# A change to a kernel

A Trainium2 kernel in raw Bass. Each change is traced through the code before it is run; then its result is given, and at the end why.

## The inputs

From the reference program:

~~~python
kernel_name = 'mk_flamingo_gated_d2_seqx_r8_8bfa4c'
~~~

The reference program's inputs, by name, type and shape:

~~~text
x: float32 [4, 256, 256]
ctx_512: float32 [4, 256, 64]
g_xattn: float32 [2]
g_ffn: float32 [2]
L0_xattn_W_k: float32 [64, 64]
L0_xattn_b_k: float32 [64]
L0_xattn_ln_gamma: float32 [256]
L0_xattn_ln_beta: float32 [256]
L0_ffn_gate_w: float32 [1024, 256]
L0_ffn_gate_b: float32 [1024]
L0_ffn_val_w: float32 [1024, 256]
L0_ffn_val_b: float32 [1024]
L0_ffn_out_w: float32 [256, 1024]
L0_ffn_out_b: float32 [256]
L1_xattn_Wq: float32 [2048, 256]
L1_xattn_w_kc_q: float32 [16, 128, 192]
L1_xattn_w_kc_kv: float32 [16, 128, 64]
L1_xattn_W_qr: float32 [16, 192, 64]
L1_xattn_W_kr: float32 [16, 64, 64]
L1_xattn_Wo: float32 [256, 2048]
L1_ffn_gating_w: float32 [256, 8]
L1_ffn_w1: float32 [8, 256, 1024]
L1_ffn_b1: float32 [8, 1024]
L1_ffn_w2: float32 [8, 1024, 256]
L1_ffn_b2: float32 [8, 256]
~~~

## The kernel

This version passes the check below. Parts that the changes do not touch are left out, as marked.

~~~python
from contextlib import ExitStack
import numpy as np
import concourse.bass as bass
from concourse import mybir
ALU = mybir.AluOpType
ACT = mybir.ActivationFunctionType
AX = mybir.AxisListType
F32 = mybir.dt.float32
F16 = mybir.dt.float16
BF16 = mybir.dt.bfloat16
U32 = mybir.dt.uint32
P = 128
B, S, D = 4, 256, 256
T = B * S
NT = T // P
TPB = S // P
KC = D // P
DC = 64
FH = 4 * D
NH, HK, DCQ = 16, 128, 192
HALF = DCQ // 2
G = 4
NG = NH // G
QT = G * HALF // P
NGB = B * NG
NHB = B * NH
NE, TOPK, EH = 8, 2, 1024
MH = EH // P
CAP = -(-T * TOPK * 5 // (NE * 4))
SLOTS = NE * CAP
W3 = CAP - 2 * P
RW = 2 * D + 2 * (1 + NE)
WS = 64.0
MAGIC = 12582912.0
PASSES = ((0, 0), (0, 1), (1, 0))
TURN = (0, 2, 1, 3)
def program(nc, A, out):
    ctx = ExitStack()
    with ctx:
        def sb(name, shape, dt=F32):
            return ctx.enter_context(nc.sbuf_tensor(name, shape, dt))
        def sem(name):
            return ctx.enter_context(nc.semaphore(name))
        def carve(arena, kb):
            at = [0]
            def take(shape, dt=F32):
                n = int(np.prod(shape)) * (4 if dt in (F32, U32) else 2) // 4
                a = arena[:, at[0]:at[0] + n]
                at[0] += n
                assert at[0] <= kb * 256, (at[0], kb)
                if dt != F32:
                    a = a.bitcast(dt)
                if len(shape) == 2:
                    a = a.rearrange("p (a b) -> p a b", a=shape[0])
                if len(shape) == 3:
                    a = a.rearrange("p (a b c) -> p a b c", a=shape[0], b=shape[1])
                return a
            return take
        psum = ctx.enter_context(nc.psum_tensor("psum", [P, 8 * 512], F32))
# ... lines 60 to 63 left out
        identf = sb("identf", [P, P])
        ident16 = sb("ident16", [P, P], F16)
        identb = sb("identb", [P, P], BF16)
        onesf = sb("onesf", [P, P])
# ... lines 68 to 80 left out
        yt_f = lp([KC, T])
        yth = yt_f[:, 0, :].bitcast(F16).rearrange("p (a b) -> p a b", a=KC)
        ytl = yt_f[:, 1, :].bitcast(F16).rearrange("p (a b) -> p a b", a=KC)
        m1 = [lp([KC, 2, NH * HALF], F16) for _ in range(2)]
        zq = lp([NH * D])
        zp = zq[:, 0:NG * 2 * 2 * P].rearrange("p (a b) -> p a b", a=NG * 2)
        nn = [lp([NH // 2, D], F16) for _ in range(2)]
        tabs = lp([2 * QT * 2 * S])
        cosq, sinq = [tabs[:, i * 2 * QT * S:(i + 1) * 2 * QT * S].rearrange("p (a b) -> p a b", a=QT) for i in range(2)]
        kvt = [lp([T], F16) for _ in range(2)]
        kvr = [lp([NT, DC], F16) for _ in range(2)]
        lw = sb("lw", [P, 34 * 256])
        se = sb("se", [P, 69 * 256])
# ... lines 94 to 125 left out
        rope = w2([QT, 512])
        qz = [w2([2, 512], F16) for _ in range(2)]
        e_sb = w2([2, 512])
        at = [w2([2, 512], F16) for _ in range(2)]
        cxn = w2([512])
        ct = [w2([512], F16) for _ in range(2)]
        kvdup = raw.rearrange("p a b -> p (a b)").rearrange("p (t j d) -> p t j d", t=NT, j=2)
        nmax = sb("nmax", [P, 2, TPB])
        esum = sb("esum", [P, 2, TPB, G])
        rsum = sb("rsum", [P, 2, TPB, G])
        kcos = sb("kcos", [P, TPB, DC])
        ksin = sb("ksin", [P, TPB, DC])
        s1 = carve(se, 69)
        r1 = s1([28 * 256])
        r2 = s1([20 * 256])
        gb_b = s1([FH])
        vb_b = s1([FH])
        ob_b = s1([D])
        gtern = s1([KC, FH], BF16)
        vtern = s1([KC, FH], BF16)
        otern = s1([FH // P, D], BF16)
        wraw = [r1[:, 2048 * i:2048 * (i + 1)] for i in range(3)]
        wq = zq.rearrange("p (a b) -> p a b", a=NH)
        kcq = tabs.rearrange("p (a b) -> p a b", a=NH)
        zl = r1[:, 0:4096].rearrange("p (a b) -> p a b", a=NG * 2 * 4)
        zr = r1[:, 4096:4096 + NG * 3 * P].rearrange("p (a b) -> p a b", a=NG)
        woT = r2[:, 0:4096].rearrange("p (a b) -> p a b", a=NH)
        kckv = r2[:, 4096:5120].rearrange("p (a b) -> p a b", a=NH)
        wabs = sb("wabs", [P, 3])
        gw = sb("gw", [P, 3])
        thr = sb("thr", [P, 3])
        nthr = sb("nthr", [P, 3])
        am = sb("am", [P, NT])
        qs = sb("qs", [P, NT])
        sgs = sb("sgs", [P, NT])
        svs = sb("svs", [P, NT])
        am2 = sb("am2", [P, NT])
        qs2 = sb("qs2", [P, NT])
        sos = sb("sos", [P, NT])
        s3 = carve(se, 69)
        eraw = s3([2, KC * EH])
        we = [[s3([2, KC * EH], F16) for _ in range(2)] for _ in range(2)]
        b2b = s3([NE, D])
        rows_w = s3([NT * RW // 2])
        rows = rows_w.bitcast(F16).rearrange("p (t c) -> p t c", t=NT)
        rows_u = rows_w.bitcast(U32).rearrange("p (t c) -> p t c", t=NT)
        rows_tok = rows_u[:, :, D]
        rows_wt = rows_w.rearrange("p (t c) -> p t c", t=NT)[:, :, D + 1:D + 1 + NE]
        yt4 = s3([KC, S])
        w3 = carve(lw, 34)
        slots_w = w3([3 * RW // 2])
        slots = slots_w.bitcast(F16).rearrange("p (i c) -> p i c", i=3)
        slots_u = slots_w.bitcast(U32).rearrange("p (i c) -> p i c", i=3)
        slots_tok = slots_u[:, :, D]
        slots_wt = slots_w.rearrange("p (i c) -> p i c", i=3)[:, :, D + 1:D + 1 + NE]
        bufT = w3([2, KC * CAP], F16)
        hs = [w3([MH, CAP], F16) for _ in range(2)]
        hr = w3([2, CAP])
        oe = w3([6, D])
        b2c = zq[:, NG * 2 * 2 * P:NG * 2 * 2 * P + NE * P].rearrange("p (e c) -> p e c", e=NE)
        b1s = sb("b1s", [P, NE * MH])
        b1w = sb("b1w", [P, NE * MH])
        gwt = sb("gwt", [P, KC, NE])
        trib = sb("trib", [P, P], BF16)
        onesb = sb("onesb", [P, P], BF16)
        iota8 = sb("iota8", [P, NE])
        spare = sb("spare", [P, 1])
        mx = sb("mx", [P, NT])
        el = sb("el", [P, NT, NE])
        es = sb("es", [P, NT])
        gates = sb("gates", [P, NT, NE])
        v8 = sb("v8", [P, NT, 8])
        i8 = sb("i8", [P, NT, 8], U32)
        idf = sb("idf", [P, NT, TOPK])
        oh = sb("oh", [P, NT, TOPK, NE])
        ohs = sb("ohs", [P, NT, NE], BF16)
        pr = sb("pr", [P, NT, TOPK, NE])
        pos = sb("pos", [P, NT, TOPK])
        val = sb("val", [P, NT, TOPK])
        base = sb("base", [P, NT, TOPK])
        sl = sb("sl", [P, NT, TOPK])
        sl2 = sb("sl2", [P, NT, TOPK])
        scat = sb("scat", [P, NT * TOPK], U32)
        wsel = sb("wsel", [P, NT, TOPK, NE])
        tokid = sb("tokid", [P, NT], U32)
        wslot = sb("wslot", [P, NE, 3])
        tslot = sb("tslot", [P, NE, 3], U32)
        thalf = sb("thalf", [P, NE])
        side = sb("side", [P, 1])
        ws = sb("ws", [P, NT])
        wn = sb("wn", [P, NT, TOPK])
        buf_d = nc.dram_tensor("dispatch", (SLOTS + P, RW // 2), U32).ap()
        x_v = A["x"].rearrange("b (h p) d -> p (b h) d", p=P)
        out_v = out[0:T, :].rearrange("(t p) d -> p t d", p=P)
        d_x, d_c, d_k, d_w, d_gb = sem("d_x"), sem("d_c"), sem("d_k"), sem("d_w"), sem("d_gb")
        d_n, d_m, d_z, d_t = sem("d_n"), sem("d_m"), sem("d_z"), sem("d_t")
        d_e, d_b, d_zero, d_scat, d_slot = sem("d_e"), sem("d_b"), sem("d_zero"), sem("d_scat"), sem("d_slot")
        d_add, d_out = [sem(f"d_add{i}") for i in range(6)], sem("d_out")
        c_dve, c_pool, c_act = sem("c_dve"), sem("c_pool"), sem("c_act")
        s_init = sem("s_init")
        s_stat, s_rstd, s_upd = sem("s_stat"), sem("s_rstd"), sem("s_upd")
        s_tanh = sem("s_tanh")
        p_kvT, a_kvT, p_kv, v_kv = sem("p_kvT"), sem("a_kvT"), sem("p_kv"), sem("v_kv")
        v_y0, p_yT0, a_yT0, p_oT, a_oT = sem("v_y0"), sem("p_yT0"), sem("a_yT0"), sem("p_oT"), sem("a_oT")
        p_sim, v_sst, g_srs, v_z, g_z, v_nm0, a_exp0 = (sem("p_sim"), sem("v_sst"), sem("g_srs"), sem("v_z"),
                                                       sem("g_z"), sem("v_nm0"), sem("a_exp0"))
        a_abs, p_abs, v_tern = sem("a_abs"), sem("p_abs"), sem("v_tern")
        v_q, p_qT, a_qT, p_gv, v_gv, a_silu = sem("v_q"), sem("p_qT"), sem("a_qT"), sem("p_gv"), sem("v_gv"), sem("a_silu")
        g_u, v_hq, p_hT, a_hT, p_fo, v_fo = sem("g_u"), sem("v_hq"), sem("p_hT"), sem("a_hT"), sem("p_fo"), sem("v_fo")
        v_qs2, a_rnd = sem("v_qs2"), sem("a_rnd")
        p_set, a_raws, a_set, g_set = sem("p_set"), sem("a_raws"), sem("a_set"), sem("g_set")
        v_y2, p_yT2, a_yT2, v_yT2 = sem("v_y2"), sem("p_yT2"), sem("a_yT2"), sem("v_yT2")
        v_kr, p_kr, a_kr, v_krl = sem("v_kr"), sem("p_kr"), sem("a_kr"), sem("v_krl")
        p_qb, v_t1, v_t2, g_rope = sem("p_qb"), sem("v_t1"), sem("v_t2"), sem("g_rope")
        p_qz, a_qz, v_qz = sem("p_qz"), sem("a_qz"), sem("v_qz")
        p_sc, v_max, a_exp, p_at, a_at, v_at, p_cx = (sem("p_sc"), sem("v_max"), sem("a_exp"), sem("p_at"),
                                                     sem("a_at"), sem("v_at"), sem("p_cx"))
        v_norm, p_ct, a_ct, v_ct, p_out = sem("v_norm"), sem("p_ct"), sem("a_ct"), sem("v_ct"), sem("p_out")
        v_y3, g_row, p_yT3, a_yT3, p_lg = sem("v_y3"), sem("g_row"), sem("p_yT3"), sem("a_yT3"), sem("p_lg")
        v_el, a_el, v_oh, p_pos, v_idx, v_meta = sem("v_el"), sem("a_el"), sem("v_oh"), sem("p_pos"), sem("v_idx"), sem("v_meta")
        a_we, v_we = sem("a_we"), sem("v_we")
        p_bT, a_bT, v_bT = sem("p_bT"), sem("a_bT"), sem("v_bT")
        p_h, a_h, v_h, g_h, p_oe, v_oe = sem("p_h"), sem("a_h"), sem("v_h"), sem("g_h"), sem("p_oe"), sem("v_oe")
        UD = 5 * FH // 8
        NCONST = 16 * 15
        KB = 3 * NG + NH // 2
        NSET = KB + 8
        def unit(u):
            if u >= 3 * NG:
                return bank[4 + u % 4][:, 0:D], st_sb[:, u % 2, 0:D], [n[:, u - 3 * NG, :] for n in nn]
            g, r = u // 3, u % 3
            bk, st = bank[4 + u % 4], st_sb[:, u % 2, :]
            if r < KC:
                bk, st = [x.rearrange("p (a b) -> p a b", a=2) for x in (bk, st)]
                return bk, st, [m[:, r, :, g * G * HALF:g * G * HALF + 2 * P] for m in m1]
            bk, st = [x.rearrange("p (a b c) -> p a b c", a=KC, b=2) for x in (bk, st)]
            return bk, st, [m[:, :, :, g * G * HALF + 2 * P:(g + 1) * G * HALF] for m in m1]
        def tiles_at(n):
            g, h = n // G, n % G
            return [c for c in {2: [QT * (g + 2)], 3: [QT * (g + 2) + 1, QT * (g + 2) + 2]}.get(h, []) if c < QT * NGB]
        def routed(n, at):
            return [n // NH - 1] if n >= NH and n % NH == at else []
        def tile_bank(c):
            return bank[(0, 1, 0)[c % QT]]
        def pair_of(b):
            return slice(TPB * b, TPB * b + TPB)
        block = ctx.enter_context(nc.Block())
        @block.sync
        def _(sp):
            for h in range(2):
                sp.dma_start(x_sb[:, 4 * h:4 * h + 4, :], x_v[:, 4 * h:4 * h + 4, :]).then_inc(d_x, 16)
            sp.dma_start(wraw[0].rearrange("p (a b) -> p a b", a=KC),
                         A["gate_wT"].rearrange("(a p) n -> p a n", p=P)).then_inc(d_w, 16)
            sp.wait_ge(d_w, 16)
            sp.dma_start(wraw[1].rearrange("p (a b) -> p a b", a=KC),
                         A["val_wT"].rearrange("(a p) n -> p a n", p=P)).then_inc(d_w, 16)
            sp.wait_ge(d_w, 32)
            sp.dma_start(wraw[2].rearrange("p (a b) -> p a b", a=FH // P),
                         A["out_wT"].rearrange("(a p) n -> p a n", p=P)).then_inc(d_w, 16)
            for dst, name in ((gb_b, "gate_b"), (vb_b, "val_b"), (ob_b, "out_b")):
                sp.dma_start(dst, A[name].partition_broadcast(P)).then_inc(d_gb, 16)
            sp.dma_start(wq, A["Wq"].rearrange("(h k) n -> k h n", k=P)).then_inc(d_m, 16)
            sp.dma_start(kcq, A["w_kc_q"].rearrange("h k n -> k h n")).then_inc(d_m, 16)
            sp.dma_start(woT, A["WoT"].rearrange("(h k) n -> k h n", k=P)).then_inc(d_n, 16)
            sp.dma_start(kckv, A["w_kc_kv"].rearrange("h k n -> k h n")).then_inc(d_n, 16)
            sp.wait_ge(v_tern, 3)
            sp.wait_ge(a_abs, 3)
            sp.dma_start(zl, A["ZL"].rearrange("a k n -> k a n")).then_inc(d_z, 16)
            sp.dma_start(zr, A["ZR"].rearrange("a k n -> k a n")).then_inc(d_z, 16)
            for i in range(SLOTS // (2 * CAP)):
                sp.dma_start(buf_d[2 * CAP * i:2 * CAP * (i + 1), :], A["empty"]).then_inc(d_zero, 16)
            sp.wait_ge(p_set, KB)
            sp.dma_start(cosq, A["cosq"]).then_inc(d_t, 16)
            sp.dma_start(sinq, A["sinq"]).then_inc(d_t, 16)
            sp.wait_ge(p_set, NSET)
            sp.wait_ge(v_fo, NT)
            sp.dma_start(b2b, A["b2"].partition_broadcast(P)).then_inc(d_b, 16)
            for j in range(2):
                sp.dma_start(b2c[j * W3:(j + 1) * W3], A["b2"][:, j * P:(j + 1) * P].partition_broadcast(W3)).then_inc(d_b, 16)
            def weights(e):
                if e >= 1:
                    sp.wait_ge(v_we, 4 * e)
                sp.dma_start(eraw[:, 0, :].rearrange("p (a b) -> p a b", a=KC),
                             A["w1"][e].rearrange("(a p) n -> p a n", p=P)).then_inc(d_e, 16)
                sp.dma_start(eraw[:, 1, :].rearrange("p (a b) -> p a b", a=MH),
                             A["w2"][e].rearrange("(a p) n -> p a n", p=P)).then_inc(d_e, 16)
            def dispatched(e):
                if e == 0:
                    sp.wait_ge(d_scat, 16 * NT * TOPK)
                else:
                    sp.wait_ge(p_bT, 2 * e)
                    sp.wait_ge(v_meta, e)
                sp.dma_start(slots_u[:, 0:2, :], buf_d[e * CAP:e * CAP + 2 * P, :].rearrange("(a p) c -> p a c", p=P))\
                    .then_inc(d_slot, 16)
                sp.dma_start(slots_u[0:W3, 2, :], buf_d[e * CAP + 2 * P:(e + 1) * CAP, :]).then_inc(d_slot, 16)
                sp.dma_start(slots_u[W3:2 * W3, 2, D:D + 1 + NE], buf_d[e * CAP + 2 * P:(e + 1) * CAP, D:D + 1 + NE])\
                    .then_inc(d_slot, 16)
            weights(0)
            weights(1)
            for b in range(B):
                sp.wait_ge(s_upd, 2 * NT + b + 1)
                if b == B - 1:
                    dispatched(0)
                sp.dma_start(out_v[:, pair_of(b), :], x_sb[:, pair_of(b), :]).then_inc(d_out, 16)
            for e in range(NE):
                if e + 1 < NE:
                    dispatched(e + 1)
                if e + 2 < NE:
                    weights(e + 2)
            sp.wait_ge(d_out, 16 * B)
            for r in range(6):
                sp.wait_ge(d_add[r], 16 * NE // 2)
        @block.gpsimd
        def _(pool):
            chain = [0]
            def link(ins):
                chain[0] += 1
                ins.then_inc(c_pool, 1)
                pool.wait_ge(c_pool, chain[0])
            nc.gpsimd.memset(onesf[:, :], 1.0).then_inc(s_init, 1)
            nc.gpsimd.memset(onesb[:, :], 1.0).then_inc(s_init, 1)
            nc.gpsimd.memset(mhalf[:, :], -0.5).then_inc(s_init, 1)
            nc.gpsimd.memset(magic[:, :], MAGIC).then_inc(s_init, 1)
            pool.wait_ge(s_init, 4)
            def inv_std(a, b, stat, src, ve, dst, eps):
                link(nc.gpsimd.tensor_scalar(ve[:, a:b], src[:, a:b, 1], eps, None, ALU.add))
                nc.gpsimd.tensor_tensor(dst[:, a:b], ve[:, a:b], mhalf[:, a:b], ALU.pow).then_inc(stat, 1)
            pool.wait_ge(s_stat, 1)
            inv_std(0, NT, s_rstd, mv, vareps, rstd, 1e-5)
            for s in range(B + 1):
                if s < B:
                    pool.wait_ge(v_sst, s + 1)
                    inv_std(TPB * s, TPB * s + TPB, g_srs, mv2, ve2, rstd2, 1e-6)
                if s >= 1:
                    b = s - 1
                    pool.wait_ge(v_z, b + 1)
                    if b == 0:
                        pool.wait_ge(d_k, 96)
                    zz = z_sb[:, TPB * b:TPB * b + TPB, :]
                    link(nc.gpsimd.tensor_tensor(zz, zz, gab.unsqueeze(1).broadcast_to([P, TPB, D]), ALU.mult))
                    nc.gpsimd.tensor_tensor(zz, zz, beb.unsqueeze(1).broadcast_to([P, TPB, D]), ALU.add)\
                        .then_inc(g_z, 1)
            def set_low(u):
                pool.wait_ge(a_set, u + 1)
                _, src, dst = unit(u)
                nc.gpsimd.tensor_tensor(dst[1], src, dst[0], ALU.subtract).then_inc(g_set, 1)
            for u in range(KB // 2):
                set_low(u)
            pool.wait_ge(s_stat, 2)
            inv_std(0, NT, s_rstd, mv, vareps, rstd, 1e-5)
            for u in range(KB // 2, KB):
                set_low(u)
            def rows_std(b):
                pool.wait_ge(s_stat, 3 + b)
                inv_std(TPB * b, TPB * b + TPB, s_rstd, mv, vareps, rstd, 1e-5)
            for t in range(NT):
                pool.wait_ge(a_silu, t + 1)
# ... lines 383 to 389 left out
            def rotate(c):
                pool.wait_ge(v_t2, 2 * c + 2)
                pool.wait_ge(v_t1, c + 1)
                if c >= QT:
                    pool.wait_ge(p_qz, c // QT)
                nc.gpsimd.tensor_tensor(rope[:, c % QT, :], t1[:, c % 2, :], t2[:, c % 2, :], ALU.add)\
                    .then_inc(g_rope, 1)
            def route_std(b):
                pool.wait_ge(s_stat, 3 + B + b)
                inv_std(TPB * b, TPB * b + TPB, s_rstd, mv, vareps, rstd, 1e-5)
            def route_rows(b):
                for t in (TPB * b, TPB * b + 1):
                    pool.wait_ge(v_y3, t + 1)
                    link(nc.gpsimd.tensor_copy(rows[:, t, 0:D], y_sb[:, t, :]))
                    nc.gpsimd.tensor_tensor(rows[:, t, D:2 * D], y_sb[:, t, :], rows[:, t, 0:D], ALU.subtract)\
                        .then_inc(g_row, 1)
            def route_out(b):
                pool.wait_ge(v_idx, b + 1)
                pool.wait_ge(g_row, TPB * (b + 1))
                if b == 0:
                    pool.wait_ge(d_zero, 16 * (SLOTS // (2 * CAP)))
                for i in range(TPB * TOPK * b, TPB * TOPK * (b + 1)):
                    nc.gpsimd.indirect_dma_start(
                        out=buf_d[:, :], out_offset=bass.IndirectOffsetOnAxis(ap=scat[:, i:i + 1], axis=0),
                        in_=rows_u[:, i // TOPK, :], in_offset=None).then_inc(d_scat, 16)
            for c in range(2 * QT):
                rotate(c)
# ... lines 417 to 428 left out
            def add_rows(e, i):
                k = 3 * e + i
                pool.wait_ge(v_oe, k + 1)
                if k == 0:
                    pool.wait_ge(d_out, 16 * B)
                if i == 0 and e >= 1:
                    for r in range(3):
                        pool.wait_ge(d_add[(3 * (e - 1) + r) % 6], 16 * ((e - 1) // 2 + 1))
                rows_out, d = (out[:, :], D) if i < 2 else (out.rearrange("t (j c) -> (t j) c", j=2), P)
                nc.gpsimd.indirect_dma_start(
                    out=rows_out, out_offset=bass.IndirectOffsetOnAxis(ap=tslot[:, e, i:i + 1], axis=0),
                    in_=oe[:, k % 6, 0:d], in_offset=None, compute_op=ALU.add).then_inc(d_add[k % 6], 16)
            for e in range(NE):
# ... lines 442 to 452 left out
        def _(act):
            A_ = nc.scalar.activation
# ... lines 455 to 460 left out
            act.dma_start(identf[:, :], A["identf"]).then_inc(d_c, 16)
            act.dma_start(ident16[:, :], A["ident16"]).then_inc(d_c, 16)
            act.dma_start(identb[:, :], A["identb"]).then_inc(d_c, 16)
            act.dma_start(gx[:, :], A["g_xattn"].partition_broadcast(P)).then_inc(d_c, 16)
# ... lines 465 to 511 left out
            def key_side(u):
                act.wait_ge(p_set, KB + u + 1)
                A_(zp[:, u, :], bank[7][:, 0:2 * P], ACT.Copy)\
                    .then_inc(a_set, 1)
            for s in range(NT + 2):
                for t in ([0, 1] if s == 0 else [s + 1] if s + 1 < NT else []):
                    act.wait_ge(p_qT, t + 1)
                    if t >= 2:
# ... lines 520 to 543 left out
            def qz_high(g):
                act.wait_ge(p_qz, g + 1)
                if g >= 2:
                    act.wait_ge(p_sc, G * (g - 1))
                A_(qz[0][:, g % 2, :].rearrange("p (a b) -> p a b", a=2), qz_ps, ACT.Copy).then_inc(a_qz, 1)
            def exps(n):
                g, h = n // G, n % G
                act.wait_ge(v_max, n + 1)
                if n >= 2:
                    act.wait_ge(p_at, n - 1)
                if h == 0 and g >= 2:
                    act.wait_ge(v_norm, g - 1)
                for st in range(TPB):
                    A_(e_sb[:, n % 2, st * S:(st + 1) * S], bank[3 + n % 2][:, st * S:(st + 1) * S], ACT.Exp,
                       bias=nmax[:, n % 2, st:st + 1], accum_out=esum[:, g % 2, st, TURN[h]:TURN[h] + 1]).then_inc(a_exp, 1)
            def at_high(n):
                act.wait_ge(p_at, n + 1)
                if n >= 2:
                    act.wait_ge(p_cx, n - 1)
                A_(at[0][:, n % 2, :], bank[5][:, :], ACT.Copy).then_inc(a_at, 1)
            def ct_high(g):
                act.wait_ge(p_ct, g + 1)
                if g >= 1:
                    act.wait_ge(p_out, g)
                A_(ct[0], bank[2][:, :], ACT.Copy).then_inc(a_ct, 1)
            def split_high(k):
                e, q = k // 4, k % 4
                act.wait_ge(d_e, 32 * (e + 1))
                if e >= 2:
                    act.wait_ge(p_oe, 3 * (e - 1))
                A_(we[q // 2][0][:, e % 2, (q % 2) * EH:(q % 2 + 1) * EH],
                   eraw[:, q // 2, (q % 2) * EH:(q % 2 + 1) * EH], ACT.Copy, scale=WS).then_inc(a_we, 1)
            def route_turned(b):
                act.wait_ge(p_yT3, b + 1)
                if b >= 1:
                    act.wait_ge(p_lg, b)
                A_(yt4, bank[0][:, :].rearrange("p (a b) -> p a b", a=KC), ACT.Copy).then_inc(a_yT3, 1)
            def route_exp(b):
                act.wait_ge(v_el, b + 1)
                A_(el[:, pair_of(b), :], el[:, pair_of(b), :], ACT.Exp).then_inc(a_el, 1)
# ... lines 584 to 603 left out
            def rows_high(e):
                act.wait_ge(p_bT, 2 * e + 1)
                if e >= 1:
                    act.wait_ge(p_h, MH * e)
                A_(bufT[:, 0, :], bank[0][:, :].bitcast(F16)[:, 0:KC * CAP], ACT.Copy).then_inc(a_bT, 1)
            rows_high(0)
            for e in range(NE):
                for m in range(MH):
                    n = e * MH + m
                    act.wait_ge(p_h, n + 1)
                    if m == 0 and e >= 1:
                        act.wait_ge(p_oe, 3 * e)
                    A_(hs[0][:, m, :], bank[2 + n % 3][:, 0:CAP], ACT.Relu, bias=b1w[:, n:n + 1]).then_inc(a_h, 1)
                if e + 1 < NE:
                    rows_high(e + 1)
# ... lines 619 to 621 left out
        def _(dve):
            V = nc.vector
            chain = [0]
            def link(ins):
                chain[0] += 1
                ins.then_inc(c_dve, 1)
                dve.wait_ge(c_dve, chain[0])
            def normed(t, sig):
                V.tensor_scalar(y_sb[:, t, :], x_sb[:, t, :], mv[:, t, 0:1], rstd[:, t:t + 1],
                                ALU.subtract, ALU.mult).then_inc(sig, 1)
            def all_stats(k):
                for t in range(NT):
                    ins = V.bn_stats(stats[:, t, :], x_sb[:, t, :])
                link(ins)
                for t in range(NT):
                    ins = V.bn_aggr(mv[:, t, :], stats[:, t, :])
                ins.then_inc(s_stat, 1)
                dve.wait_ge(s_rstd, k)
# ... lines 640 to 647 left out
            def ternary(i, dst):
                if i == 0:
                    dve.wait_ge(p_abs, 1)
                    link(V.tensor_scalar(gw[:, :], bank[3][:, 0:3], 1.0 / (FH * D), 1e-5, ALU.mult, ALU.max))
                    V.tensor_scalar(thr[:, :], gw[:, :], 0.5, None, ALU.mult)
                    link(V.tensor_scalar(nthr[:, :], gw[:, :], -0.5, None, ALU.mult))
                link(V.tensor_scalar(dst, wraw[i], nthr[:, i:i + 1], None, ALU.is_lt))
                V.scalar_tensor_tensor(dst, wraw[i], thr[:, i:i + 1], dst, ALU.is_gt, ALU.subtract)\
                    .then_inc(v_tern, 1)
# ... lines 657 to 721 left out
            def stats_of(b):
                for t in (TPB * b, TPB * b + 1):
                    ins = V.bn_stats(stats[:, t, :], x_sb[:, t, :])
                link(ins)
                for t in (TPB * b, TPB * b + 1):
                    ins = V.bn_aggr(mv[:, t, :], stats[:, t, :])
                ins.then_inc(s_stat, 1)
            def norm_rows(b):
                dve.wait_ge(s_rstd, 3 + b)
                for t in (TPB * b, TPB * b + 1):
                    normed(t, v_y2)
# ... lines 733 to 797 left out
            def turn(c):
                dve.wait_ge(p_qb, c + 1)
                if c >= 2:
                    dve.wait_ge(g_rope, c - 1)
                r = tile_bank(c).rearrange("p (h s) -> p h s", h=2)
                sn = sinq[:, c % QT, :].rearrange("p (h s) -> p h s", h=2)
                o = t2[:, c % 2, :].rearrange("p (h s) -> p h s", h=2)
                V.tensor_tensor(o[:, 0, :], r[:, 1, :], sn[:, 0, :], ALU.mult).then_inc(v_t2, 1)
                V.tensor_tensor(o[:, 1, :], r[:, 0, :], sn[:, 1, :], ALU.mult).then_inc(v_t2, 1)
                V.tensor_tensor(t1[:, c % 2, :], tile_bank(c)[:, :], cosq[:, c % QT, :], ALU.mult).then_inc(v_t1, 1)
            def qz_low(g):
                dve.wait_ge(a_qz, g + 1)
                hi, lo = [q[:, g % 2, :].rearrange("p (a b) -> p a b", a=2) for q in qz]
                V.tensor_tensor(lo, qz_ps, hi, ALU.subtract).then_inc(v_qz, 1)
            def maxima(n):
                dve.wait_ge(p_sc, n + 1)
                if n >= 2:
                    dve.wait_ge(a_exp, TPB * (n - 1))
                V.tensor_reduce(nmax[:, n % 2, :], bank[3 + n % 2][:, :].rearrange("p (a b) -> p a b", a=TPB),
                                AX.X, ALU.max, negate=True).then_inc(v_max, 1)
            def at_low(n):
                dve.wait_ge(a_at, n + 1)
                V.tensor_tensor(at[1][:, n % 2, :], bank[5][:, :], at[0][:, n % 2, :], ALU.subtract).then_inc(v_at, 1)
            def norm(g):
                dve.wait_ge(a_exp, TPB * G * (g + 1))
                rs = rsum[:, g % 2].rearrange("p a b -> p (a b)")
                link(V.reciprocal(rs, esum[:, g % 2].rearrange("p a b -> p (a b)")))
                dve.wait_ge(p_cx, G * (g + 1))
                if g >= 1:
                    dve.wait_ge(p_ct, g)
                V.tensor_tensor(cxn.rearrange("p (a b) -> p a b", b=DC),
                                bank[6][:, :].rearrange("p (a b) -> p a b", b=DC),
                                rs.unsqueeze(2).broadcast_to([P, TPB * G, DC]), ALU.mult).then_inc(v_norm, 1)
            def ct_low(g):
                dve.wait_ge(a_ct, g + 1)
                V.tensor_tensor(ct[1], bank[2][:, :], ct[0], ALU.subtract).then_inc(v_ct, 1)
            def update(b):
                dve.wait_ge(p_out, NG * (b + 1))
                ts = slice(TPB * b, TPB * b + TPB)
                V.scalar_tensor_tensor(x_sb[:, ts, :], bank[7][:, :].rearrange("p (a b) -> p a b", a=TPB), tgx1[:, 0:1],
                                       x_sb[:, ts, :], ALU.mult, ALU.add).then_inc(s_upd, 1)
            def split_low(k):
                e, q = k // 4, k % 4
                part = slice((q % 2) * EH, (q % 2 + 1) * EH)
                dve.wait_ge(a_we, k + 1)
                V.scalar_tensor_tensor(we[q // 2][1][:, e % 2, part], eraw[:, q // 2, part], WS,
                                       we[q // 2][0][:, e % 2, part], ALU.mult, ALU.subtract).then_inc(v_we, 1)
            def route_stats(b):
                dve.wait_ge(s_upd, 2 * NT + b + 1)
                stats_of(b)
            def route_norm(b):
                dve.wait_ge(s_rstd, 3 + B + b)
                for t in (TPB * b, TPB * b + 1):
                    normed(t, v_y3)
            def route_logits(b):
                ts = pair_of(b)
                dve.wait_ge(p_lg, b + 1)
                lg = bank[0][:, 0:TPB * NE].rearrange("p (a b) -> p a b", a=TPB)
                link(V.tensor_reduce(mx[:, ts], lg, AX.X, ALU.max))
                V.tensor_tensor(el[:, ts, :], lg, mx[:, ts].unsqueeze(2).broadcast_to([P, TPB, NE]), ALU.subtract)\
                    .then_inc(v_el, 1)
# ... lines 859 to 889 left out
            def route_place(b):
# ... lines 891 to 897 left out
                link(V.tensor_reduce(pos[:, ts, :], pr[:, ts, :, :], AX.X, ALU.add))
                V.tensor_scalar(val[:, ts, :], pos[:, ts, :], float(CAP), None, ALU.is_lt)
                link(V.tensor_scalar(base[:, ts, :], idf[:, ts, :], float(CAP), None, ALU.mult))
                link(V.tensor_tensor(sl[:, ts, :], pos[:, ts, :], base[:, ts, :], ALU.add))
                link(V.scalar_tensor_tensor(sl2[:, ts, :], sl[:, ts, :], spare[:, 0:1], val[:, ts, :],
# ... lines 903 to 909 left out
                    qz_low(0)
            maxima(0)
            maxima(1)
            for n in range(NHB):
                g, h = n // G, n % G
                if n % 2 == 1 and n + 1 < NHB:
                    maxima(n + 1)
                at_low(n)
                if h == 0 and g >= 1:
                    norm(g - 1)
                if n % 2 == 1 and n + 2 < NHB:
                    maxima(n + 2)
                for c in tiles_at(n):
                    turn(c)
                if h == 1 and g + 1 < NGB:
                    qz_low(g + 1)
                if h == 2 and g >= 1:
                    ct_low(g - 1)
                if h == 3 and g >= 1 and g % NG == 0:
                    update(g // NG - 1)
                if n in (24, 28, 32, 36):
                    split_low((n - 24) // 4)
                for b in routed(n, 3):
                    route_stats(b)
                for b in routed(n, 4):
                    route_norm(b)
                for b in routed(n, 9):
                    route_logits(b)
                for b in routed(n, 11):
                    route_pick(b)
                for b in routed(n, 13):
                    route_place(b)
            norm(NGB - 1)
            ct_low(NGB - 1)
            update(B - 1)
            V.tensor_scalar(b1w[:, :], b1s[:, :], WS, None, ALU.mult)
            route_stats(B - 1)
            route_norm(B - 1)
            route_logits(B - 1)
            route_pick(B - 1)
            route_place(B - 1)
            dve.wait_ge(d_b, 48)
            def rows_low(e):
                dve.wait_ge(p_bT, 2 * e + 2)
                if e >= 1:
                    dve.wait_ge(p_h, MH * e)
                V.tensor_copy(bufT[:, 1, :], bank[1][:, :].bitcast(F16)[:, 0:KC * CAP]).then_inc(v_bT, 1)
            def slot_meta(e):
                dve.wait_ge(d_slot, 48 * (e + 1))
                V.tensor_copy(wslot[:, e, :], slots_wt[:, :, e])
                link(V.tensor_copy(thalf[:, e:e + 1], slots_tok[:, 2:3]))
                link(V.tensor_scalar(thalf[:, e:e + 1], thalf[:, e:e + 1], 2.0, side[:, 0:1], ALU.mult, ALU.add))
                V.tensor_copy(tslot[:, e, 2:3], thalf[:, e:e + 1])
                V.tensor_copy(tslot[:, e, 0:2], slots_tok[:, 0:2]).then_inc(v_meta, 1)
            rows_low(0)
            slot_meta(0)
            for e in range(NE):
                for m in range(MH):
                    n = e * MH + m
                    dve.wait_ge(a_h, n + 1)
                    if n >= 2:
                        dve.wait_ge(g_h, n - 1)
                    V.tensor_scalar(hr[:, n % 2, :], bank[2 + n % 3][:, 0:CAP], b1w[:, n:n + 1], 0.0, ALU.add, ALU.max)\
                        .then_inc(v_h, 1)
                if e + 1 < NE:
                    rows_low(e + 1)
                    slot_meta(e + 1)
                    for q in range(4):
                        split_low(4 * (e + 1) + q)
                for i in range(3):
                    k = 3 * e + i
                    d, bias = (D, b2b) if i < 2 else (P, b2c)
                    dve.wait_ge(p_oe, k + 1)
                    if k >= 6:
                        dve.wait_ge(d_add[k % 6], 16 * (k // 6))
                    link(V.scalar_tensor_tensor(oe[:, k % 6, 0:d], bank[5 + i][:, 0:d], 1.0 / (WS * WS), bias[:, e, :],
                                                ALU.mult, ALU.add))
                    V.tensor_scalar(oe[:, k % 6, 0:d], oe[:, k % 6, 0:d], wslot[:, e, i:i + 1], None, ALU.mult)\
                        .then_inc(v_oe, 1)
        @block.tensor
        def _(pe):
            M = nc.tensor.matmul
            TR = nc.tensor.transpose
            pe.wait_ge(d_k, 96)
            for i in range(2):
                M(bank[i][0:DC, :], wkT[0:DC, :], ctxT[0:DC, 512 * i:512 * i + 512], start=True, stop=True)\
                    .then_inc(p_kvT, 1)
            for t in range(NT):
                ins = M(bank[2][:, t * DC:(t + 1) * DC], ctxT[0:DC, t * P:(t + 1) * P], wkT[0:DC, :],
                        start=True, stop=True)
            ins.then_inc(p_kv, 1)
            pe.wait_ge(d_c, NCONST)
            for s in range(B + 1):
                if s < B:
                    pe.wait_ge(v_y0, TPB * (s + 1))
                    if s >= 2:
                        pe.wait_ge(a_yT0, s - 1)
                    for it in range(TPB):
                        for jc in range(KC):
                            ins = TR(bank[4 + s % 2][:, jc * S + it * P:jc * S + (it + 1) * P],
                                     y_sb[:, TPB * s + it, jc * P:(jc + 1) * P], identf[:, :])
                    ins.then_inc(p_yT0, 1)
# ... lines 1012 to 1036 left out
            for u in range(KB):
# ... lines 1038 to 1048 left out
                elif u % 3 < KC:
                    kc = u % 3
                    for hh in range(G):
                        h = u // 3 * G + hh
                        ins = M(bk.rearrange("p (a b) -> p a b", a=2)[:, :, hh * DC:(hh + 1) * DC],
                                wq[:, h, kc * P:(kc + 1) * P],
                                kcq[:, h, :].rearrange("p (a b) -> p a b", a=2)[:, :, 0:DC], start=True, stop=True)
                else:
                    for kc in range(KC):
                        for hh in range(G):
                            h, at32 = u // 3 * G + hh, 32 * (0, 2, 1, 3)[hh]
                            ins = M(bk.rearrange("p (a b c) -> p a b c", a=KC, b=2)[:, kc, :, at32:at32 + 32],
                                    wq[:, h, kc * P:(kc + 1) * P],
                                    kcq[:, h, :].rearrange("p (a b) -> p a b", a=2)[:, :, DC:HALF],
                                    start=True, stop=True)
                ins.then_inc(p_set, 1)
            def key_side(u):
                if u == 0:
                    pe.wait_ge(d_z, 32)
                pe.wait_ge(a_set, KB + u)
                g = u // 2
                for j in range(2):
                    M(bank[7][:, j * DC:(j + 1) * DC], zl[:, 4 * u + j, :], zr[:, g, j * DC:(j + 1) * DC],
                      start=True, stop=True)
                for j in range(2):
                    ins = M(bank[7][:, P:2 * P], zl[:, 4 * u + 2 + j, :], zr[:, g, (1 + j) * P:(2 + j) * P],
                            start=(j == 0), stop=(j == 1))
                ins.then_inc(p_set, 1)
            def turn_q(t):
                pe.wait_ge(v_q, t + 1)
                if t >= 1:
                    pe.wait_ge(a_qT, t)
                for kc in range(KC):
                    ins = TR(bank[0][:, 0:P].bitcast(BF16)[:, kc * P:(kc + 1) * P], q_sb[:, t, kc * P:(kc + 1) * P],
                             identb[:, :])
                ins.then_inc(p_qT, 1)
            for s in range(NT + 2):
# ... lines 1086 to 1090 left out
                if s < NT:
# ... lines 1092 to 1096 left out
                    for w, o in ((vtern, 3), (gtern, 1)):
                        for i in range(2):
                            for kc in range(KC):
                                ins = M(bank[o + i][:, :], qT[:, s % 2, kc * P:(kc + 1) * P],
                                        w[:, kc, 512 * i:512 * i + 512], start=(kc == 0), stop=(kc == KC - 1))
                    ins.then_inc(p_gv, 1)
                    if s + 1 < NT:
# ... lines 1104 to 1121 left out
            for b in range(B):
# ... lines 1123 to 1127 left out
                for it in range(TPB):
                    for kc in range(KC):
                        ins = TR(bank[b % 2][:, kc * S + it * P:kc * S + (it + 1) * P],
                                 y_sb[:, TPB * b + it, kc * P:(kc + 1) * P], identf[:, :])
                ins.then_inc(p_yT2, 1)
            pe.wait_ge(v_kr, 2)
# ... lines 1134 to 1138 left out
            def queries(c):
# ... lines 1140 to 1150 left out
                for half in range(2):
                    n = 0
                    for a, w in PASSES:
                        for kc in range(KC):
                            ins = M(tile_bank(c)[:, half * S:(half + 1) * S], m1[w][:, kc, half, col:col + P],
                                    (yth, ytl)[a][:, kc, b * S:(b + 1) * S], start=(n == 0), stop=(n == 5))
                            n += 1
                ins.then_inc(p_qb, 1)
# ... lines 1159 to 1203 left out
            def turn_scores(n):
                pe.wait_ge(a_exp, TPB * (n + 1))
                if n >= 1:
                    pe.wait_ge(v_at, n)
                for st in range(TPB):
                    for lt in range(TPB):
                        ins = TR(bank[5][:, lt * S + st * P:lt * S + (st + 1) * P],
                                 e_sb[:, n % 2, st * S + lt * P:st * S + (lt + 1) * P], identf[:, :])
                ins.then_inc(p_at, 1)
# ... lines 1213 to 1227 left out
            def turn_context(g):
                pe.wait_ge(v_norm, g + 1)
                pe.wait_ge(v_qz, min(g + 3, NGB))
                for st in range(TPB):
                    for pair in range(2):
                        ins = TR(bank[2][:, pair * S + st * P:pair * S + (st + 1) * P],
                                 cxn[:, st * S + pair * P:st * S + (pair + 1) * P], identf[:, :])
                ins.then_inc(p_ct, 1)
# ... lines 1236 to 1249 left out
            def route_turn(b):
                pe.wait_ge(v_y3, TPB * (b + 1))
                pe.wait_ge(v_t1, min(QT * (NG * (b + 1) + 3), QT * NGB))
                for it in range(TPB):
                    for kc in range(KC):
                        ins = TR(bank[0][:, kc * S + it * P:kc * S + (it + 1) * P],
                                 y_sb[:, TPB * b + it, kc * P:(kc + 1) * P], identf[:, :])
                ins.then_inc(p_yT3, 1)
            def route_logits(b):
                pe.wait_ge(a_yT3, b + 1)
                pe.wait_ge(v_t1, min(QT * (NG * (b + 1) + 4), QT * NGB))
                for t in range(TPB):
                    for kc in range(KC):
                        ins = M(bank[0][:, t * NE:(t + 1) * NE], yt4[:, kc, t * P:(t + 1) * P], gwt[:, kc, :],
                                start=(kc == 0), stop=(kc == KC - 1))
                ins.then_inc(p_lg, 1)
            def route_count(b):
                pe.wait_ge(v_oh, b + 1)
                pe.wait_ge(v_t1, min(QT * (NG * (b + 1) + 5), QT * NGB))
                oh2 = ohs[:, :, :].rearrange("p a b -> p (a b)")
                t0 = TPB * b
                M(bank[0][:, 0:TPB * NE], trib[:, :], oh2[:, t0 * NE:(t0 + TPB) * NE], start=True, stop=False,
                  skip_group_check=True)
                for j in range(t0):
                    M(bank[0][:, 0:TPB * NE], onesb[:, :], oh2[:, j * NE:(j + TPB) * NE], start=False, stop=False,
                      skip_group_check=True)
                M(bank[0][:, NE:2 * NE], onesb[:, :], oh2[:, 0:NE], start=False, stop=True,
                  skip_group_check=True).then_inc(p_pos, 1)
            for g in range(2):
                for c in range(QT * g, QT * g + QT):
                    queries(c)
                if g == 0:
                    latent(0)
            scores(0)
            for n in range(NHB):
                g, h = n // G, n % G
                if n % 2 == 1 and n + 1 < NHB:
                    scores((n + 1) // 2)
                turn_scores(n)
                if n >= 1:
                    context(n - 1)
                for b in routed(n, 6):
                    pe.wait_ge(a_yT3, b + 1)
                for b in routed(n, 10):
                    pe.wait_ge(v_el, b + 1)
                for b in routed(n, 14):
                    pe.wait_ge(v_idx, b + 1)
                for c in tiles_at(n):
                    queries(c)
                if h == 1 and g + 1 < NGB:
                    latent(g + 1)
                if h == 2 and g >= 1:
                    turn_context(g - 1)
                if h == 3 and g >= 1:
                    project(g - 1)
                for b in routed(n, 5):
                    route_turn(b)
                for b in routed(n, 8):
                    route_logits(b)
                for b in routed(n, 12):
                    route_count(b)
            context(NHB - 1)
            turn_context(NGB - 1)
            project(NGB - 1)
            route_turn(B - 1)
            route_logits(B - 1)
            route_count(B - 1)
            def turn_rows(e):
                pe.wait_ge(d_slot, 48 * (e + 1))
                if e == 0:
                    pe.wait_ge(v_idx, B)
                if e >= 1:
                    pe.wait_ge(a_bT, e)
                    pe.wait_ge(v_bT, e)
                for part in range(2):
                    o = bank[part][:, :].bitcast(F16)
                    for kc in range(KC):
                        for i in range(3):
                            w = min(P, CAP - P * i)
                            ins = TR(o[:, kc * CAP + i * P:kc * CAP + i * P + w],
                                     slots[0:w, i, part * D + kc * P:part * D + (kc + 1) * P], ident16[0:w, 0:w])
                    ins.then_inc(p_bT, 1)
            turn_rows(0)
            for e in range(NE):
                pe.wait_ge(a_bT, e + 1)
                pe.wait_ge(v_bT, e + 1)
                pe.wait_ge(v_we, 4 * (e + 1))
                for m in range(MH):
                    n = e * MH + m
                    if n >= 3:
                        pe.wait_ge(v_h, n - 2)
                    k = 0
                    for a, w in PASSES:
                        for kc in range(KC):
                            ins = M(bank[2 + n % 3][:, 0:CAP], we[0][w][:, e % 2, kc * EH + m * P:kc * EH + (m + 1) * P],
                                    bufT[:, a, kc * CAP:(kc + 1) * CAP], start=(k == 0), stop=(k == 5))
                            k += 1
                    ins.then_inc(p_h, 1)
                if e + 1 < NE:
                    turn_rows(e + 1)
                if e >= 1:
                    pe.wait_ge(v_oe, 3 * e)
                for i in range(2):
                    for m in range(MH):
                        if i == 0:
                            pe.wait_ge(g_h, e * MH + m + 1)
                        for k, (a, w) in enumerate(PASSES):
                            ins = M(bank[5 + i][:, 0:D], hs[a][:, m, i * P:(i + 1) * P],
                                    we[1][w][:, e % 2, m * D:(m + 1) * D],
                                    start=(m == 0 and k == 0), stop=(m == MH - 1 and k == 2))
                    ins.then_inc(p_oe, 1)
                for m in range(MH):
                    for k, (a, w) in enumerate(PASSES):
                        for j in range(2):
                            ins = M(bank[7][j * W3:(j + 1) * W3, 0:P], hs[a][:, m, 2 * P:CAP],
                                    we[1][w][:, e % 2, m * D + j * P:m * D + (j + 1) * P],
                                    start=(m == 0 and k == 0), stop=(m == MH - 1 and k == 2), skip_group_check=True)
                ins.then_inc(p_oe, 1)
def tables():
    def rot(length, dim):
        inv = (1.0 / np.float32(10000.0) ** (np.arange(0, dim, 2, dtype=np.float32) / np.float32(dim))).astype(np.float32)
        f = np.arange(length, dtype=np.float32)[:, None] * inv[None, :]
        return np.repeat(np.sin(f), 2, axis=-1), np.repeat(np.cos(f), 2, axis=-1)
    sin, cos = rot(S, DCQ)
    sign = np.where(np.arange(DCQ) < HALF, -1.0, 1.0).astype(np.float32)
    sin = sin * sign
    at = np.concatenate([np.arange(2 * P) % DC, DC + np.arange(P) % (HALF - DC)])
    both = [np.stack([t[:, at].T, t[:, at + HALF].T], axis=1) for t in (cos, sin)]
    cosq, sinq = [(b.reshape(QT, P, 2 * S).transpose(1, 0, 2) / np.float32(WS)).astype(np.float32) for b in both]
    ks, kc = rot(S, DC)
    ks = ks * np.where(np.arange(DC) < DC // 2, -1.0, 1.0).astype(np.float32)
    kcos, ksin = [t.reshape(TPB, P, DC).transpose(1, 0, 2).astype(np.float32) for t in (kc, ks)]
    eye = np.eye(P, dtype=np.float32)
    empty = np.zeros((2 * CAP, RW // 2), np.uint32)
    empty[:, D] = T + np.arange(2 * CAP) % CAP
    return {
        "cosq": cosq, "sinq": sinq, "kcos": kcos, "ksin": ksin, "identf": eye, "ident16": eye.astype(np.float16),
        "identb": eye.astype(mybir.dt.np(BF16)), "trib": np.triu(np.ones((P, P), np.float32), 1).astype(mybir.dt.np(BF16)),
        "spare": SLOTS + np.arange(P, dtype=np.float32).reshape(P, 1), "side": (np.arange(P) // W3).astype(np.float32).reshape(P, 1),
        "tokid": np.arange(T, dtype=np.uint32).reshape(NT, P).T, "empty": empty,
        "iota8": np.tile(np.arange(NE, dtype=np.float32), (P, 1)),
    }
def kernel(**inputs):
# ... lines 1393 to 1422 left out
    for name, v in arrays.items():
        v = np.ascontiguousarray(v)
        feeds[f"in_{name}"] = v
        aps[name] = nc.dram_tensor(f"in_{name}", v.shape, mybir.dt.from_np(v.dtype), kind="ExternalInput").ap()
    out = nc.dram_tensor("out_x", (T + CAP, D), F32, kind="ExternalOutput").ap()
# ... lines 1428 to 1431 left out
~~~

## The check

Each version is built for the chip and then run in the instruction-level simulator with its race detector on. The run must end, and the outputs must be finite and agree with the reference within bounds. A version can fail by a data race, a semaphore race, a deadlock, NaN or inf, wrong values, a read of memory that it has not written, or a refusal by the build. The simulator fills memory that was never written with NaN and refuses most reads of bytes that still belong to an earlier tile.

## Change 1, to the kernel above

~~~diff
--- before.py
+++ after.py
@@ -173,11 +173,11 @@
         rows_wt = rows_w.rearrange("p (t c) -> p t c", t=NT)[:, :, D + 1:D + 1 + NE]
         yt4 = s3([KC, S])
         w3 = carve(lw, 34)
-        slots_w = w3([3 * RW // 2])
-        slots = slots_w.bitcast(F16).rearrange("p (i c) -> p i c", i=3)
-        slots_u = slots_w.bitcast(U32).rearrange("p (i c) -> p i c", i=3)
-        slots_tok = slots_u[:, :, D]
-        slots_wt = slots_w.rearrange("p (i c) -> p i c", i=3)[:, :, D + 1:D + 1 + NE]
+        slots_w = w3([2 * 3 * RW // 2])
+        slots = slots_w.bitcast(F16).rearrange("p (r i c) -> p r i c", r=2, i=3)
+        slots_u = slots_w.bitcast(U32).rearrange("p (r i c) -> p r i c", r=2, i=3)
+        slots_tok = slots_u[:, :, :, D]
+        slots_wt = slots_w.rearrange("p (r i c) -> p r i c", r=2, i=3)[:, :, :, D + 1:D + 1 + NE]
         bufT = w3([2, KC * CAP], F16)
         hs = [w3([MH, CAP], F16) for _ in range(2)]
         hr = w3([2, CAP])
@@ -219,7 +219,7 @@
         out_v = out[0:T, :].rearrange("(t p) d -> p t d", p=P)
         d_x, d_c, d_k, d_w, d_gb = sem("d_x"), sem("d_c"), sem("d_k"), sem("d_w"), sem("d_gb")
         d_n, d_m, d_z, d_t = sem("d_n"), sem("d_m"), sem("d_z"), sem("d_t")
-        d_e, d_b, d_zero, d_scat, d_slot = sem("d_e"), sem("d_b"), sem("d_zero"), sem("d_scat"), sem("d_slot")
+        d_e, d_b, d_zero, d_scat, d_slot = sem("d_e"), sem("d_b"), sem("d_zero"), sem("d_scat"), [sem(f"d_slot{i}") for i in range(2)]
         d_add, d_out = [sem(f"d_add{i}") for i in range(6)], sem("d_out")
         c_dve, c_pool, c_act = sem("c_dve"), sem("c_pool"), sem("c_act")
         s_init = sem("s_init")
@@ -312,25 +312,25 @@
             def dispatched(e):
                 if e == 0:
                     sp.wait_ge(d_scat, 16 * NT * TOPK)
-                else:
-                    sp.wait_ge(p_bT, 2 * e)
-                    sp.wait_ge(v_meta, e)
-                sp.dma_start(slots_u[:, 0:2, :], buf_d[e * CAP:e * CAP + 2 * P, :].rearrange("(a p) c -> p a c", p=P))\
-                    .then_inc(d_slot, 16)
-                sp.dma_start(slots_u[0:W3, 2, :], buf_d[e * CAP + 2 * P:(e + 1) * CAP, :]).then_inc(d_slot, 16)
-                sp.dma_start(slots_u[W3:2 * W3, 2, D:D + 1 + NE], buf_d[e * CAP + 2 * P:(e + 1) * CAP, D:D + 1 + NE])\
-                    .then_inc(d_slot, 16)
+                elif e >= 2:
+                    sp.wait_ge(p_bT, 2 * (e - 1))
+                    sp.wait_ge(v_meta, e - 1)
+                sp.dma_start(slots_u[:, e % 2, 0:2, :], buf_d[e * CAP:e * CAP + 2 * P, :].rearrange("(a p) c -> p a c", p=P))\
+                    .then_inc(d_slot[e % 2], 16)
+                sp.dma_start(slots_u[0:W3, e % 2, 2, :], buf_d[e * CAP + 2 * P:(e + 1) * CAP, :]).then_inc(d_slot[e % 2], 16)
+                sp.dma_start(slots_u[W3:2 * W3, e % 2, 2, D:D + 1 + NE], buf_d[e * CAP + 2 * P:(e + 1) * CAP, D:D + 1 + NE])\
+                    .then_inc(d_slot[e % 2], 16)
             weights(0)
             weights(1)
             for b in range(B):
                 sp.wait_ge(s_upd, 2 * NT + b + 1)
                 if b == B - 1:
                     dispatched(0)
+                    dispatched(1)
                 sp.dma_start(out_v[:, pair_of(b), :], x_sb[:, pair_of(b), :]).then_inc(d_out, 16)
             for e in range(NE):
-                if e + 1 < NE:
-                    dispatched(e + 1)
                 if e + 2 < NE:
+                    dispatched(e + 2)
                     weights(e + 2)
             sp.wait_ge(d_out, 16 * B)
             for r in range(6):
@@ -955,12 +955,12 @@
                     dve.wait_ge(p_h, MH * e)
                 V.tensor_copy(bufT[:, 1, :], bank[1][:, :].bitcast(F16)[:, 0:KC * CAP]).then_inc(v_bT, 1)
             def slot_meta(e):
-                dve.wait_ge(d_slot, 48 * (e + 1))
-                V.tensor_copy(wslot[:, e, :], slots_wt[:, :, e])
-                link(V.tensor_copy(thalf[:, e:e + 1], slots_tok[:, 2:3]))
+                dve.wait_ge(d_slot[e % 2], 48 * (e // 2 + 1))
+                V.tensor_copy(wslot[:, e, :], slots_wt[:, e % 2, :, e])
+                link(V.tensor_copy(thalf[:, e:e + 1], slots_tok[:, e % 2, 2:3]))
                 link(V.tensor_scalar(thalf[:, e:e + 1], thalf[:, e:e + 1], 2.0, side[:, 0:1], ALU.mult, ALU.add))
                 V.tensor_copy(tslot[:, e, 2:3], thalf[:, e:e + 1])
-                V.tensor_copy(tslot[:, e, 0:2], slots_tok[:, 0:2]).then_inc(v_meta, 1)
+                V.tensor_copy(tslot[:, e, 0:2], slots_tok[:, e % 2, 0:2]).then_inc(v_meta, 1)
             rows_low(0)
             slot_meta(0)
             for e in range(NE):
@@ -1315,7 +1315,7 @@
             route_logits(B - 1)
             route_count(B - 1)
             def turn_rows(e):
-                pe.wait_ge(d_slot, 48 * (e + 1))
+                pe.wait_ge(d_slot[e % 2], 48 * (e // 2 + 1))
                 if e == 0:
                     pe.wait_ge(v_idx, B)
                 if e >= 1:
@@ -1327,7 +1327,7 @@
                         for i in range(3):
                             w = min(P, CAP - P * i)
                             ins = TR(o[:, kc * CAP + i * P:kc * CAP + i * P + w],
-                                     slots[0:w, i, part * D + kc * P:part * D + (kc + 1) * P], ident16[0:w, 0:w])
+                                     slots[0:w, e % 2, i, part * D + kc * P:part * D + (kc + 1) * P], ident16[0:w, 0:w])
                     ins.then_inc(p_bT, 1)
             turn_rows(0)
             for e in range(NE):
~~~

### Trace

1. The diff, hunk by hunk.
 - `slots_w` doubles to `2 * 3 * RW // 2` words. `slots`, `slots_u`, `slots_tok` and `slots_wt` gain a leading dimension `r`. `bufT`, `hs`, `hr` and `oe` move up in arena `lw`.
 - `d_slot` becomes a list of two semaphores.
 - `dispatched(e)` writes half `e % 2` and increments `d_slot[e % 2]`. It has no wait of its own at e = 1, and from e = 2 it waits for `p_bT` 2(e-1) and `v_meta` e-1.
 - The SP order becomes `dispatched(0)`, `dispatched(1)`, the last `x_sb` store, then `dispatched(e + 2)` before `weights(e + 2)`.
 - `slot_meta` reads half `e % 2` after `d_slot[e % 2]` reaches 48(e//2+1).
 - `turn_rows` has the same wait and reads the same half into banks 0 and 1.

2. Constants. CAP = 10240/32 = 320, W3 = 64, RW = 530, RW//2 = 265. The new `slots_w` has 3180//2 = 1590 words. The U32 view is 2·3·265 = 1590 and the F16 view is 2·3·530 = 3180, so both rearranges divide exactly. Half 1 starts at word 795, byte 3180, which is aligned for 4-byte and 2-byte elements.

3. Does `lw` still hold `w3`? In words: slots 1590, bufT 640, hs 2·1280 = 2560, hr 640, oe 1536. The sum is 6966 against 34·256 = 8704. The assert `at[0] <= kb * 256` holds with 1738 words over. The `lw` tensor itself does not grow, so no total SBUF figure changes.

4. Indexing. `slots_tok` is [P, 2, 3], so `slots_tok[:, e % 2, 2:3]` is [P, 1] and `slots_tok[:, e % 2, 0:2]` is [P, 2], matching `thalf` and `tslot`. `slots_wt` is [P, 2, 3, 8], and `[:, e % 2, :, e]` is [P, 3], matching `wslot[:, e, :]`. The first DMA has destination [128, 2, 265] and a source of the same shape. The second is [64, 265] and the third is [64, 9] on partitions 64 to 127. Partitions come from dim 0 in each. The shapes agree.

5. Is each byte read in half 1 written first? `turn_rows(1)` reads `slots[0:w, 1, i, ...]` with w = 128, 128, 64. Columns 0 to 511 for i = 0, 1 come from the first DMA, and for i = 2 on 64 partitions from the second. `slot_meta(1)` reads words 256 and 258 of i = 2 on all 128 partitions: 0 to 63 from the second DMA, 64 to 127 from the third. Nothing unwritten is read, and half 0 is identical.

6. Does `dispatched(1)` read `buf_d` before the scatters have landed? It has no wait, but SP has just passed `sp.wait_ge(d_scat, 16 * NT * TOPK)` = 256 in `dispatched(0)`. All sixteen scatters increment by 16, so 256 is the full total. The Trainium skill's DMA page states that only a full count means all data landed. The SP instruction stream carries that wait ahead of the later DMAs. The rows for expert 1, 320 to 639, are complete.

7. Does the early write of half 1 (words 795 to 1589 of `lw`) hit live attention data? Tiles of `w2` probably share these bytes; the line that makes `w2` is left out. SP has passed `s_upd` 2·NT+4 = 20, which DVE raises in `update(3)` after `p_out` 16. The printed chains are `e_sb` → `turn_scores` → `at` → `context` → `cxn` → `turn_context` → `ct` → `project`, so their readers precede that point. `rope`, `t1` and `t2` are consumed ahead of the scores by way of `g_rope` and `p_qz`. The `d_scat` wait also places SP after `v_idx` 4 and `g_row` 8, so the `y_sb` readers of the routing stage are behind it wherever `y_sb` lies. No printed accessor of the arena is still open.

8. The moved tiles. ACT's `rows_high(0)` writes `bufT` after `p_bT` 1, which PE raises only after `d_slot[0]` 48, hence after step 7's point. DVE's `rows_low(0)` waits for `p_bT` 2. `hs`, `hr` and `oe` follow `p_h` and `p_oe`. Each first write inherits the same ordering. Could `bufT` overlap half 1? It starts at word 1590, exactly past it.

9. Reuse of a half. `dispatched(2)` overwrites half 0 and waits for `p_bT` 2, both transposed parts of expert 0, and for `v_meta` 1, on the last DVE instruction of `slot_meta(0)`. The earlier `wslot` read there precedes two linked instructions on the strict FIFO engine. `dispatched(3)` waits for `p_bT` 4 and `v_meta` 2, expert 1's readers of half 1. `dispatched(7)` waits for 12 and 6, and expert 5 used half 1. The write follows the readers in all three.

10. Semaphore values. `d_slot[0]`: experts 0, 2, 4, 6 bring 48, 96, 144, 192, and the waits 48(e//2+1) ask for the same. `d_slot[1]`: experts 1, 3, 5, 7 likewise. Can a later load fill an earlier wait? Increments of expert 2 start only after `p_bT` 2 and `v_meta` 1, and both follow the PE and DVE waits for 48. Expert 1's load, in flight beside expert 0's, counts on the other semaphore. The split is therefore exact.

11. Can the engines block one another? SP e = 0: `dispatched(2)` needs `p_bT` 2 and `v_meta` 1, which need only load 0. Then `weights(2)` needs `v_we` 8. DVE reaches `split_low(4..7)` after `rows_low(1)` and `slot_meta(1)`, which need load 1, already issued. `weights(1)` is issued before the store loop after `v_we` 4. SP e = 1: `dispatched(3)` needs `p_bT` 4, `v_meta` 2; `weights(3)` needs `v_we` 12, after `rows_low(2)`, and load 2 is issued by then. At e = 5 SP issues load 7 and weights 7; e = 6, 7 issue nothing. No cycle forms. The final store is issued after `dispatched(1)`, which adds no wait, so `d_out` 64 still arrives for `add_rows`.

12. Orders lost with the removed waits. Formerly PE's `turn_rows(e+1)` followed `slot_meta(e)` indirectly through the load. Does PE need that? It writes banks 0 and 1, whose readers are awaited by `a_bT` and `v_bT` e+1, and reads no `tslot` or `wslot`. `eraw` is guarded by `v_we` 4e, whose increments follow `a_we`. In SP's loop the values in front of `weights(e + 2)` are still `p_bT` 2(e+1) and `v_meta` e+1. Nothing printed leaned on the lost order.

13. Other users of the name. `wait_ge` on a list would fail at build, but every printed use is indexed. Gpsimd lines 442 to 452 are left out and rest on no guess. One semaphore is added; the printed list is under the 256 on the core, of which some are reserved.

14. Weighing. The riskiest new access is the load of half 1 in `dispatched(1)`, with no wait of its own. `sp.wait_ge(d_scat, 16 * NT * TOPK)` and the `s_upd` wait ahead of it close both its source and its destination. Reuse is closed by `p_bT` 2(e-1) and `v_meta` e-1. No fault was found, so the forecast is that the version will pass.

Verdict before the run: it passes the check (chance of passing: 93 in 100).

### Result

The version passed the check. It also gave the right result on a Trainium2 chip.

## Why change 1 passed

A near version failed with a semaphore race:

~~~text
SemaphoreRace: PE (I-7204) waits for semaphore $113 d_slot >= 48, which can be met by SP (I-95) (incremented it to 16), SP (I-96) (incremented it to 32), SP (I-97) (incremented it to 48) and also by SP (I-98) (incremented it to 64), SP (I-99) (incremented it to 80), SP (I-100) (incremented it to 96): on hardware the wait may pass after either.
~~~

From that version to this one:

~~~diff
--- before.py
+++ after.py
@@ -220,5 +220,5 @@
         d_x, d_c, d_k, d_w, d_gb = sem("d_x"), sem("d_c"), sem("d_k"), sem("d_w"), sem("d_gb")
         d_n, d_m, d_z, d_t = sem("d_n"), sem("d_m"), sem("d_z"), sem("d_t")
-        d_e, d_b, d_zero, d_scat, d_slot = sem("d_e"), sem("d_b"), sem("d_zero"), sem("d_scat"), sem("d_slot")
+        d_e, d_b, d_zero, d_scat, d_slot = sem("d_e"), sem("d_b"), sem("d_zero"), sem("d_scat"), [sem(f"d_slot{i}") for i in range(2)]
         d_add, d_out = [sem(f"d_add{i}") for i in range(6)], sem("d_out")
         c_dve, c_pool, c_act = sem("c_dve"), sem("c_pool"), sem("c_act")
@@ -317,8 +317,8 @@
                     sp.wait_ge(v_meta, e - 1)
                 sp.dma_start(slots_u[:, e % 2, 0:2, :], buf_d[e * CAP:e * CAP + 2 * P, :].rearrange("(a p) c -> p a c", p=P))\
-                    .then_inc(d_slot, 16)
-                sp.dma_start(slots_u[0:W3, e % 2, 2, :], buf_d[e * CAP + 2 * P:(e + 1) * CAP, :]).then_inc(d_slot, 16)
+                    .then_inc(d_slot[e % 2], 16)
+                sp.dma_start(slots_u[0:W3, e % 2, 2, :], buf_d[e * CAP + 2 * P:(e + 1) * CAP, :]).then_inc(d_slot[e % 2], 16)
                 sp.dma_start(slots_u[W3:2 * W3, e % 2, 2, D:D + 1 + NE], buf_d[e * CAP + 2 * P:(e + 1) * CAP, D:D + 1 + NE])\
-                    .then_inc(d_slot, 16)
+                    .then_inc(d_slot[e % 2], 16)
             weights(0)
             weights(1)
@@ -956,5 +956,5 @@
                 V.tensor_copy(bufT[:, 1, :], bank[1][:, :].bitcast(F16)[:, 0:KC * CAP]).then_inc(v_bT, 1)
             def slot_meta(e):
-                dve.wait_ge(d_slot, 48 * (e + 1))
+                dve.wait_ge(d_slot[e % 2], 48 * (e // 2 + 1))
                 V.tensor_copy(wslot[:, e, :], slots_wt[:, e % 2, :, e])
                 link(V.tensor_copy(thalf[:, e:e + 1], slots_tok[:, e % 2, 2:3]))
@@ -1316,5 +1316,5 @@
             route_count(B - 1)
             def turn_rows(e):
-                pe.wait_ge(d_slot, 48 * (e + 1))
+                pe.wait_ge(d_slot[e % 2], 48 * (e // 2 + 1))
                 if e == 0:
                     pe.wait_ge(v_idx, B)
~~~

The riskiest point is that `dispatched(0)` and `dispatched(1)` are issued back to back. Six DMAs of 16 increments each are then in flight together.

The near version sent all six to one `d_slot`. Its message says that PE's wait for 48 can be met by I-95 to I-97 and also by I-98 to I-100. These are likely the three loads of expert 0 and the three of expert 1. The wait could then pass on a mix, with `slots` half 0 still incomplete.

The message reports the breach, and the rule behind it stands in the Trainium skill's DMA page: engines finish independently, so in-flight buffers that share a semaphore can fill each other's count, and each slot needs its own.

Here `.then_inc(d_slot[e % 2], 16)` keeps the loads apart, and PE and DVE wait for `48 * (e // 2 + 1)` on the matching semaphore. Expert 2 returns to `d_slot[0]` only after `sp.wait_ge(p_bT, 2 * (e - 1))` and `sp.wait_ge(v_meta, e - 1)`, values 2 and 1. Both follow the consumers' waits for 48. The same two waits protect half 0 from being overwritten. `dispatched(1)` needs no wait of its own, because SP has already passed `d_scat` 256.

The trace in hindsight. The forecast was right, and step 10 decided it: expert 1's load "counts on the other semaphore", and expert 2's increments follow both consumers' waits. Step 9 closes reuse of the halves.

Step 11 is false in "which need only load 0": `p_bT` 2 also needs `v_idx` 4, and `v_meta` 1 also needs `d_b` 48. Neither depends on `dispatched(2)`, so no cycle follows. The recounted 1590, 6966 and 1738 words, `s_upd` 20, and waits 12 and 6 for expert 7 are right.

Step 7 rested on left-out lines for `w2`, `context` and `project`. The passing run finds no race there in the simulator, and the chip run gave the right result.

To carry over. When one buffer becomes two, a second group of DMA loads may be in flight before the first has landed, and a wait takes the first group's count alone, check that each half has its own semaphore. Check also that the next load of a half is issued only after every consumer has passed its wait and read that half.
